# A change to a kernel

A Trainium2 kernel in raw Bass. Each change is traced through the code before it is run; then its result is given, and at the end why.

## The inputs

From the reference program:

~~~python
kernel_name = 'mk_dlrm_tower_d1_rec_r8_0ac960'
~~~

The reference program's inputs, by name, type and shape:

~~~text
dense_ctx: float32 [512, 16]
ids: int32 [512, 39]
tbl_0: float32 [125000, 16]
tbl_1: float32 [1250, 16]
tbl_2: float32 [12500, 16]
tbl_3: float32 [1000, 16]
tbl_4: float32 [1250, 16]
tbl_5: float32 [1250, 16]
tbl_6: float32 [1000, 16]
tbl_7: float32 [1000, 16]
tbl_8: float32 [12500, 16]
tbl_9: float32 [1000, 16]
tbl_10: float32 [12500, 16]
tbl_11: float32 [12500, 16]
tbl_12: float32 [125000, 16]
tbl_13: float32 [12500, 16]
tbl_14: float32 [1250, 16]
tbl_15: float32 [125000, 16]
tbl_16: float32 [12500, 16]
tbl_17: float32 [1000, 16]
tbl_18: float32 [12500, 16]
tbl_19: float32 [125000, 16]
tbl_20: float32 [1000, 16]
tbl_21: float32 [12500, 16]
tbl_22: float32 [12500, 16]
tbl_23: float32 [1250, 16]
tbl_24: float32 [125000, 16]
tbl_25: float32 [12500, 16]
tbl_26: float32 [1000, 16]
tbl_27: float32 [1000, 16]
tbl_28: float32 [12500, 16]
tbl_29: float32 [1250, 16]
tbl_30: float32 [1250, 16]
tbl_31: float32 [125000, 16]
tbl_32: float32 [1000, 16]
tbl_33: float32 [125000, 16]
tbl_34: float32 [12500, 16]
tbl_35: float32 [125000, 16]
tbl_36: float32 [1250, 16]
tbl_37: float32 [1000, 16]
tbl_38: float32 [125000, 16]
W_top1: float32 [272, 512]
b_top1: float32 [512]
W_top2: float32 [512, 256]
b_top2: float32 [256]
W_top3: float32 [256, 1]
L0_rec_w0: float32 [39, 39, 128]
L0_rec_w1: float32 [39, 64, 128]
L0_rec_w2: float32 [39, 64, 128]
L0_rec_b0: float32 [128]
L0_rec_b1: float32 [128]
L0_rec_b2: float32 [128]
~~~

## The kernel

This version passes the check below.

~~~python
import concourse.bass as bass
from concourse import mybir
from contextlib import ExitStack
BATCH, FIELDS, DIM = 512, 39, 16
PART = 128
OUT = 128
KEEP = OUT // 2
SUB = 32
N = DIM * SUB
CHUNKS = BATCH // SUB
BODY = 4
LOOPS = CHUNKS // BODY
BY = PART // SUB
GATHERS = -(-FIELDS // BY)
ROT = FIELDS // 2 + 1
ROT_PER_TILE = PART // FIELDS
T0 = -(-ROT // ROT_PER_TILE)
ROWS0 = ROT_PER_TILE * FIELDS
LAST0 = (ROT - (T0 - 1) * ROT_PER_TILE) * FIELDS
T1 = -(-FIELDS // 2)
WRAP = 2 * GATHERS
GT = 2
G0 = -(-T0 // GT)
G1 = T1 // GT
SPLIT = {0: (1,), 1: (2, 5, 8), 2: (2, 5, 8)}
WHOLE_CHUNK = G0 + 2 * G1 - sum(map(len, SPLIT.values()))
SPLIT_CHUNK = sum(map(len, SPLIT.values()))
WHOLE_SLOTS = 4
RAW_SLOTS = 2
PART_SLOTS = 4
LAG = 2
SECTION = 4
SECTIONS = T1 // SECTION
STORES = 5
H1, H2, DENSE = 512, 256, 16
def tower(nc, A, fields, out):
    fp32, fp32r, i32 = mybir.dt.float32, mybir.dt.float32r, mybir.dt.int32
    ALU, ACT = mybir.AluOpType, mybir.ActivationFunctionType
    RELU = ACT.Relu
    with ExitStack() as ctx:
        def sb(name, shape, dt=fp32):
            return ctx.enter_context(nc.sbuf_tensor(name, shape, dt))
        def bank(name):
            return ctx.enter_context(nc.psum_tensor(name, [PART, N], fp32))
        def sem(name):
            return ctx.enter_context(nc.semaphore(name))
        w0 = sb("w0", [PART, T0, OUT])
        w1 = sb("w1", [PART, T1, OUT])
        w2 = sb("w2", [PART, T1, OUT])
        w_high = sb("w_high", [PART, GT * SPLIT_CHUNK + 2, OUT], fp32r)
        w_low = sb("w_low", [PART, GT * SPLIT_CHUNK + 2, OUT], fp32r)
        wt3 = sb("wt3", [PART, H2 // PART])
        bias = sb("bias", [PART, 3])
        bt1 = sb("bt1", [PART, H1 // PART])
        bt2 = sb("bt2", [PART, H2 // PART])
        ident = sb("ident", [PART, PART])
        ids_all = sb("ids_all", [PART, CHUNKS, GATHERS], i32)
        base = sb("base", [PART, GATHERS], i32)
        rows_all = sb("rows_all", [PART, CHUNKS, GATHERS], i32)
        idx = sb("idx", [PART, GATHERS], i32)
        emb = sb("emb", [PART, GATHERS * DIM])
        xt = sb("xt", [PART, 2, PART])
        rot = sb("rot", [ROWS0, T0, N])
        rep = sb("rep", [ROWS0, N])
        bc = sb("bc", [PART, T1, N])
        whole = sb("whole", [PART, WHOLE_SLOTS, GT, N])
        raw = sb("raw", [PART, RAW_SLOTS, GT, N])
        high = sb("high", [PART, PART_SLOTS, GT, N], fp32r)
        low = sb("low", [PART, PART_SLOTS, GT, N], fp32r)
        stack_raw = sb("stack_raw", [PART, N])
        stack = sb("stack", [PART, N], fp32r)
        direct = [sb(f"direct{n}", [PART, 2, N]) for n in range(2)]
        halves = [sb(f"sum{n}", [PART, 2, n * SUB]) for n in (8, 4, 2)]
        logits = sb("logits", [PART, 2, BATCH])
        dense = sb("dense", [PART, BATCH // PART, DENSE])
        denseT = sb("denseT", [DENSE, BATCH])
        w0_rev = whole[:, 0:2].rearrange("p a b n -> p (a b n)")[:, 0:T0 * OUT].rearrange("p (t s) -> p t s", s=OUT)
        wt1 = bc[:, 0:2, :]
        wt1_dense = bc[0:DENSE, 2, :]
        wt2 = bc[:, 3:5, :].rearrange("p a (b n) -> p (a b) n", n=H2)
        h1 = whole[:, 0:2].rearrange("p a b n -> p (a b) n")
        h2 = whole[:, 2]
        y = whole[0:1, 3, 0]
        z = [bank(f"z{n}") for n in range(3)]
        xk = [bank(f"xk{n}") for n in range(2)]
        tp = bank("tp")
        top = [bank(f"top{n}") for n in range(2)]
        h1_banks = (top[0], top[1], tp, z[0])
        ids_in = sem("ids_in")
        w0_in = sem("w0_in")
        w12_in = sem("w12_in")
        small_in = sem("small_in")
        top_in = sem("top_in")
        ident_zero = sem("ident_zero")
        ident_ready = sem("ident_ready")
        w0_ready = sem("w0_ready")
        idx_ready = sem("idx_ready")
        gathered = sem("gathered")
        transposed = sem("transposed")
        xt_ready = sem("xt_ready")
        stored = sem("stored")
        rot_free = sem("rot_free")
        bc_free = sem("bc_free")
        rot_first = sem("rot_first")
        rot_rest = sem("rot_rest")
        bc_in = [sem(f"bc_in{n}") for n in range(SECTIONS)]
        whole_ready = sem("whole_ready")
        whole_free = sem("whole_free")
        raw_ready = sem("raw_ready")
        high_ready = sem("high_ready")
        low_ready = sem("low_ready")
        parts_free = sem("parts_free")
        stack_ready = sem("stack_ready")
        stack_high = sem("stack_high")
        stack_low = sem("stack_low")
        stack_free = sem("stack_free")
        w_split = sem("w_split")
        sp_step = sem("sp_step")
        z_read = [sem(f"z_read{n}") for n in range(3)]
        x_ready = [sem(f"x_ready{n}") for n in range(2)]
        direct_free = sem("direct_free")
        summed = sem("summed")
        dense_t = sem("dense_t")
        dense_ready = sem("dense_ready")
        h1_done = sem("h1_done")
        h1_ready = sem("h1_ready")
        h2_done = sem("h2_done")
        h2_ready = sem("h2_ready")
        y_done = sem("y_done")
        y_ready = sem("y_ready")
        written = sem("written")
        pool_step = sem("pool_step")
        block = ctx.enter_context(nc.Block())
        CHUNK_ROWS = (FIELDS + WRAP) * N
        STEP = [(1, g) for g in range(G1)] + [(0, g) for g in range(G0)] + [(2, g) for g in range(G1)]
        def is_split(layer, g):
            return g in SPLIT[layer]
        def number(layer, g, final):
            kind = is_split(layer, g)
            n = sum(is_split(*x) == kind for x in STEP[:STEP.index((layer, g))])
            first = sum(is_split(0, h) == kind for h in range(G0))
            return n + (0 if final and layer == 2 else first)
        def whole_at(c, layer, g, final=False):
            return c * WHOLE_CHUNK + number(layer, g, final)
        def split_at(c, layer, g, final=False):
            return c * SPLIT_CHUNK + number(layer, g, final)
        S0 = len(SPLIT[0])
        SPLIT_GROUPS = [x for x in STEP if is_split(*x)]
        PARTS_AT = {x: GT * n for n, x in enumerate(SPLIT_GROUPS)}
        FIRST_WHOLE = next(g for g in range(G0) if not is_split(0, g))
        def split_before(c):
            return c * SPLIT_CHUNK + (S0 + len(SPLIT[1]))
        ROWS = (ROWS0, PART, PART)
        HEAD = 1
        HEAD2 = 1
        split_weights = [(GT * n + u, (w0, w1, w2)[layer], GT * g + u)
                         for n, (layer, g) in enumerate(SPLIT_GROUPS) for u in range(GT)]
        split_weights += [(GT * SPLIT_CHUNK + n, w, T1 - 1) for n, w in enumerate((w1, w2))]
        @block.sync
        def _(sp):
            sp.dma_start(ids_all[:, :, :], A["ids"]).then_inc(ids_in, 16)
            sp.dma_start(base[:, :], A["base"]).then_inc(ids_in, 16)
            full = (T0 - 1) * ROWS0
            for src, dst in ((A["w0_fwd"], w0), (A["w0_rev"], w0_rev)):
                sp.dma_start(dst[0:ROWS0, 0:T0 - 1, :], src[0:full, :].rearrange("(t p) s -> p t s", p=ROWS0)).then_inc(w0_in, 16)
                sp.dma_start(dst[0:LAST0, T0 - 1, :], src[full:full + LAST0, :]).then_inc(w0_in, 16)
            for name, dst in (("L0_rec_w1", w1), ("L0_rec_w2", w2)):
                flat = A[name].rearrange("h k s -> (h k) s")
                body = (T1 - 1) * PART
                sp.dma_start(dst[:, 0:T1 - 1, :], flat[0:body, :].rearrange("(t p) s -> p t s", p=PART)).then_inc(w12_in, 16)
                for part in range(2):
                    sp.dma_start(dst[part * KEEP:(part + 1) * KEEP, T1 - 1, :], flat[body:body + KEEP, :]).then_inc(w12_in, 16)
            def load_rotations(at):
                for r in range(ROT_PER_TILE):
                    src = bass.AP(fields.tensor, at, [[N, FIELDS], [1, N]])
                    sp.dma_start(rep[r * FIELDS:(r + 1) * FIELDS, :], src).then_inc(rot_first, 16)
                for first, last, arrived in ((0, GT, rot_first), (GT, T0, rot_rest)):
                    for r in range(ROT_PER_TILE):
                        tiles = len(range(r + first * ROT_PER_TILE, min(ROT, last * ROT_PER_TILE), ROT_PER_TILE))
                        src = bass.AP(fields.tensor, at + (first * ROT_PER_TILE + r) * N, [[N, FIELDS], [ROT_PER_TILE * N, tiles], [1, N]])
                        sp.dma_start(rot[r * FIELDS:(r + 1) * FIELDS, first:first + tiles, :], src).then_inc(arrived, 16)
            def load_broadcasts(at, c):
                for n in range(SECTIONS):
                    sp.wait_ge(bc_free, c * SECTIONS + (n + 1))
                    for parity in range(2):
                        first = 2 * SECTION * n + parity
                        tiles = len(range(first, min(FIELDS, 2 * SECTION * (n + 1)), 2))
                        src = bass.AP(fields.tensor, at + first * N, [[0, KEEP], [2 * N, tiles], [1, N]])
                        sp.dma_start(bc[parity * KEEP:(parity + 1) * KEEP, SECTION * n:SECTION * n + tiles, :], src).then_inc(bc_in[n], 16)
                src = bass.AP(fields.tensor, at + (FIELDS - 1) * N, [[0, KEEP], [1, N]])
                sp.dma_start(bc[KEEP:PART, T1 - 1, :], src).then_inc(bc_in[SECTIONS - 1], 16)
            def body(i, last):
                for q in range(BODY):
                    c = i * BODY + q
                    load_broadcasts((i * BODY + q) * CHUNK_ROWS, c)
                    if q < BODY - 1 or not last:
                        sp.wait_ge(stored, (c + 2) * (16 * STORES))
                        sp.sem_inc(sp_step, 1)
                        sp.wait_ge(rot_free, c + 1)
                        sp.sem_inc(sp_step, 1)
                        load_rotations((c + 1) * CHUNK_ROWS)
            sp.wait_ge(stored, 16 * STORES)
            load_rotations(0)
            with sp.Fori(0, LOOPS - 1) as i:
                body(i, False)
            body(LOOPS - 1, True)
            sp.wait_ge(bc_free, (CHUNKS + 1) * SECTIONS)
            sp.dma_start(wt1[:, :, :], A["W_top1"][0:2 * OUT, :].rearrange("(t p) n -> p t n", p=PART)).then_inc(top_in, 16)
            sp.dma_start(wt1_dense[:, :], A["W_top1"][2 * OUT:2 * OUT + DENSE, :]).then_inc(top_in, 16)
            sp.dma_start(wt2[:, :, :], A["W_top2"].rearrange("(t p) n -> p t n", p=PART)).then_inc(top_in, 16)
            sp.wait_ge(y_ready, 1)
            sp.dma_start(out.rearrange("(a b) c -> a (b c)", a=1), y).then_inc(written, 16)
            sp.wait_ge(written, 16)
        @block.gpsimd
        def _(pool):
            pool.memset(ident[:, :], 0.0).then_inc(ident_zero, 1)
            pool.wait_ge(ident_zero, 1)
            pool.affine_select(out=ident[:, :], in_=ident[:, :], compare_op=ALU.not_equal, fill=1.0,
                               base=0, pattern=[[-1, PART]], channel_multiplier=1).then_inc(ident_ready, 1)
            pool.wait_ge(ids_in, 32)
            pool.tensor_tensor(rows_all[:, :, :], ids_all[:, :, :], base[:, None, :].to_broadcast([PART, CHUNKS, GATHERS]), ALU.add).then_inc(idx_ready, 1)
            def gather():
                for j in range(GATHERS):
                    pool.indirect_dma_start(emb[:, j * DIM:(j + 1) * DIM], None, A["tables"],
                                            bass.IndirectOffsetOnAxis(idx[:, j:j + 1], 0)).then_inc(gathered, 16)
            for c in range(2):
                pool.wait_ge(idx_ready, c + 1)
                if c:
                    pool.wait_ge(transposed, c)
                pool.tensor_copy(idx[:, :], rows_all[:, c, :]).then_inc(idx_ready, 1)
                pool.wait_ge(idx_ready, c + 2)
                gather()
            def body(i, last):
                for q in range(BODY):
                    c = i * BODY + q
                    if not (last and q >= BODY - 2):
                        pool.wait_ge(transposed, c + 2)
                        pool.sem_inc(pool_step, 1)
                        pool.tensor_copy(idx[:, :], rows_all[:, c + 2, :]).then_inc(idx_ready, 1)
                        pool.wait_ge(idx_ready, c + 4)
                        pool.sem_inc(pool_step, 1)
                        gather()
                    for layer in range(3):
                        pool.wait_ge(z_read[layer], c + 2)
                    src = direct[q % 2]
                    width = DIM
                    for n, dst in enumerate(halves + [logits[:, :, bass.ds(c * SUB, SUB)]]):
                        width //= 2
                        pool.wait_ge(summed, c * 4 + (n + 1))
                        if n == 1:
                            pool.sem_inc(direct_free, 1)
                        dst = dst[:, :, :]
                        pool.tensor_tensor(dst, src[:, :, 0:width * SUB], src[:, :, width * SUB:2 * width * SUB], ALU.add).then_inc(summed, 1)
                        src = dst
            pool.sem_inc(summed, 1)
            with pool.Fori(0, LOOPS - 1) as i:
                body(i, False)
            body(LOOPS - 1, True)
        @block.scalar
        def _(act):
            for layer in range(3):
                act.dma_start(bias[:, layer:layer + 1], A[f"L0_rec_b{layer}"].rearrange("(s a) -> s a", a=1)).then_inc(small_in, 16)
            act.dma_start(dense[:, :, :], A["dense_ctx"].rearrange("(j p) c -> p j c", p=PART)).then_inc(small_in, 16)
            with nc.allow_non_contiguous_dma(reason="small columns"):
                act.dma_start(wt3[:, :], A["W_top3"].rearrange("(t p) n -> p (t n)", p=PART)).then_inc(top_in, 16)
                act.dma_start(bt1[:, :], A["b_top1"].rearrange("(t p) -> p t", p=PART)).then_inc(top_in, 16)
                act.dma_start(bt2[:, :], A["b_top2"].rearrange("(t p) -> p t", p=PART)).then_inc(top_in, 16)
            def store(c, first=False):
                act.wait_ge(transposed, c + 1)
                if not first:
                    act.wait_ge(stored, c * (16 * STORES))
                head = PART // DIM
                rest = (GATHERS - head) * DIM
                act.activation(xt[:, 0, :], tp[:, 0:PART], ACT.Copy).then_inc(xt_ready, 1)
                act.activation(xt[0:rest, 1, :], tp[0:rest, PART:2 * PART], ACT.Copy).then_inc(xt_ready, 1)
                act.wait_ge(xt_ready, c * 2 + 2)
                at = c * CHUNK_ROWS
                turns = GATHERS * N
                for to, parts in ((0, BY), (FIELDS * N, 2)):
                    act.dma_start(bass.AP(fields.tensor, at + to, [[SUB, PART], [turns, parts], [1, SUB]]),
                                  xt[:, 0, 0:parts * SUB].rearrange("p (f b) -> p f b", b=SUB)).then_inc(stored, 16)
                    parts = min(parts, BY - 1)
                    act.dma_start(bass.AP(fields.tensor, at + (to + head * N), [[SUB, rest], [turns, parts], [1, SUB]]),
                                  xt[0:rest, 1, 0:parts * SUB].rearrange("p (f b) -> p f b", b=SUB)).then_inc(stored, 16)
                act.dma_start(bass.AP(fields.tensor, at + (FIELDS - 1) * N, [[SUB, DIM], [1, SUB]]),
                              xt[0:DIM, 1, (BY - 1) * SUB:PART]).then_inc(stored, 16)
            def kept(layer):
                act.activation(xk[layer][0:KEEP, :], z[layer][0:KEEP, :], RELU, bias=bias[0:KEEP, layer:layer + 1]).then_inc(x_ready[layer], 1)
                act.activation(xk[layer][KEEP:OUT, :], z[layer][0:KEEP, :], RELU, bias=bias[0:KEEP, layer:layer + 1]).then_inc(x_ready[layer], 1)
            def layer0_out(c, b):
                act.wait_ge(whole_free, whole_at(c, 0, G0 - 1) + (1 + WHOLE_SLOTS))
                act.wait_ge(stack_ready, c * 2 + 3)
                kept(0)
                act.wait_ge(direct_free, c + 2)
                act.activation(direct[b][0:KEEP, 0, :], z[0][KEEP:OUT, :], RELU, bias=bias[KEEP:OUT, 0:1]).then_inc(z_read[0], 1)
            def layer1_out(c, b):
                act.wait_ge(stack_free, c * 2 + 2)
                act.wait_ge(stack_ready, c * 2 + 2)
                kept(1)
                act.activation(direct[b][KEEP:OUT, 0, :], z[1][KEEP:OUT, :], RELU, bias=bias[KEEP:OUT, 1:2]).then_inc(z_read[1], 1)
            def layer2_out(c, b):
                act.wait_ge(stack_free, c * 2 + 3)
                act.activation(direct[b][:, 1, :], z[2][:, :], RELU, bias=bias[:, 2:3]).then_inc(z_read[2], 1)
            def high_part(count, k, layer):
                act.wait_ge(raw_ready, count + 1)
                act.wait_ge(parts_free, count + 1)
                m = ROWS[layer]
                act.activation(high[0:m, k % PART_SLOTS], raw[0:m, k % RAW_SLOTS], ACT.Copy).then_inc(high_ready, 1)
            def high_group(i, q, layer, g, final):
                high_part(split_at(i * BODY + q, layer, g, final), split_at(q, layer, g, final), layer)
            def stack_part(c, n):
                act.wait_ge(stack_ready, c * 2 + (n + 3))
                act.wait_ge(stack_free, c * 2 + (n + 1))
                act.activation(stack[:, :], stack_raw[:, :], ACT.Copy).then_inc(stack_high, 1)
            def body(i, last):
                for q in range(BODY):
                    c = i * BODY + q
                    final = last and q == BODY - 1
                    for g in SPLIT[1][HEAD:]:
                        high_group(i, q, 1, g, final)
                    stack_part(c, 0)
                    if not final:
                        for g in SPLIT[0]:
                            high_group(i, q, 0, g, final)
                    layer1_out(c, q % 2)
                    for g in SPLIT[2][:HEAD2]:
                        high_group(i, q, 2, g, final)
                    if not final:
                        layer0_out(c, (q + 1) % 2)
                    if not (last and q >= BODY - 2):
                        store(c + 2)
                    for g in SPLIT[2][HEAD2:]:
                        high_group(i, q, 2, g, final)
                    stack_part(c, 1)
                    if not final:
                        for g in SPLIT[1][:HEAD]:
                            high_group(i, q + 1, 1, g, final)
                    layer2_out(c, q % 2)
            act.wait_ge(small_in, 64)
            store(0, first=True)
            act.wait_ge(dense_t, 1)
            act.activation(denseT[:, :], top[0][0:DENSE, :], ACT.Copy).then_inc(dense_ready, 1)
            act.wait_ge(w12_in, 96)
            act.wait_ge(w0_ready, 2)
            for n, w, t in split_weights:
                m = ROWS0 if w is w0 else PART
                act.activation(w_high[0:m, n, :], w[0:m, t, :], ACT.Copy).then_inc(w_split, 1)
            for n in range(S0):
                high_part(n, n, 0)
            act.wait_ge(whole_free, G0 - S0 + WHOLE_SLOTS)
            kept(0)
            act.wait_ge(direct_free, 1)
            act.activation(direct[0][0:KEEP, 0, :], z[0][KEEP:OUT, :], RELU, bias=bias[KEEP:OUT, 0:1]).then_inc(z_read[0], 1)
            for g in SPLIT[1][:HEAD]:
                high_group(0, 0, 1, g, False)
            store(1)
            with act.Fori(0, LOOPS - 1) as i:
                body(i, False)
            body(LOOPS - 1, True)
            act.wait_ge(top_in, 16 * 6)
            act.wait_ge(whole_free, CHUNKS * WHOLE_CHUNK + WHOLE_SLOTS)
            for m in range(H1 // PART):
                act.wait_ge(h1_done, m + 1)
                act.activation(h1[:, m, :], h1_banks[m][:, :], RELU, bias=bt1[:, m:m + 1]).then_inc(h1_ready, 1)
            for m in range(H2 // PART):
                act.wait_ge(h2_done, m + 1)
                act.activation(h2[:, m, :], z[1 + m][:, :], RELU, bias=bt2[:, m:m + 1]).then_inc(h2_ready, 1)
            act.wait_ge(y_done, 1)
            act.activation(y, xk[0][0:1, :], ACT.Copy).then_inc(y_ready, 1)
        @block.vector
        def _(dve):
            dve.wait_ge(w0_in, 64)
            nc.vector.tensor_tensor(w0[0:ROWS0, 0:T0 - 1, :], w0[0:ROWS0, 0:T0 - 1, :], w0_rev[0:ROWS0, 0:T0 - 1, :], ALU.add).then_inc(w0_ready, 1)
            nc.vector.tensor_tensor(w0[0:LAST0, T0 - 1, :], w0[0:LAST0, T0 - 1, :], w0_rev[0:LAST0, T0 - 1, :], ALU.add).then_inc(w0_ready, 1)
            dve.sem_inc(whole_free, WHOLE_SLOTS)
            dve.sem_inc(low_ready, RAW_SLOTS)
            dve.sem_inc(parts_free, PART_SLOTS)
            dve.sem_inc(stack_ready, 2)
            dve.sem_inc(stack_low, 1)
            dve.sem_inc(stack_free, 1)
            dve.sem_inc(bc_free, SECTIONS)
            dve.sem_inc(direct_free, 2)
            dve.wait_ge(w12_in, 96)
            dve.wait_ge(w_split, len(split_weights))
            for n, w, t in split_weights:
                m = ROWS0 if w is w0 else PART
                nc.vector.tensor_tensor(w_low[0:m, n, :], w[0:m, t, :], w_high[0:m, n, :], ALU.subtract).then_inc(w_split, 1)
            dve.wait_ge(w0_ready, 2)
            def layer0_products(whole_count, whole_k, split_count, split_k, fills):
                dve.wait_ge(rot_first, fills * (32 * ROT_PER_TILE))
                w = n = 0
                for g in range(G0):
                    if g == 1:
                        dve.wait_ge(rot_rest, fills * (16 * ROT_PER_TILE))
                    tiles = slice(GT * g, GT * g + GT)
                    twice = rep[:, None, :].to_broadcast([ROWS0, GT, N])
                    if is_split(0, g):
                        dve.wait_ge(low_ready, split_count + (n + 1))
                        nc.vector.tensor_tensor(raw[0:ROWS0, (split_k + n) % RAW_SLOTS], rot[:, tiles, :], twice, ALU.mult).then_inc(raw_ready, 1)
                        n += 1
                        continue
                    dve.wait_ge(whole_free, whole_count + (w + 1))
                    slot = (whole_k + w) % WHOLE_SLOTS
                    w += 1
                    if g < G0 - 1:
                        ins = nc.vector.tensor_tensor(whole[0:ROWS0, slot], rot[:, tiles, :], twice, ALU.mult)
                    else:
                        ins = nc.vector.tensor_tensor(whole[0:LAST0, slot, 0], rot[0:LAST0, T0 - 1, :], rep[0:LAST0, :], ALU.mult)
                    ins.then_inc(whole_ready, 1)
                for n in range(S0):
                    low_part(split_count + n, split_k + n, 0)
            def low_part(count, k, layer):
                m = ROWS[layer]
                dve.wait_ge(high_ready, count + 1)
                nc.vector.tensor_tensor(low[0:m, k % PART_SLOTS], raw[0:m, k % RAW_SLOTS], high[0:m, k % PART_SLOTS], ALU.subtract).then_inc(low_ready, 1)
            def field_products(i, q, layer, final, hook):
                c = i * BODY + q
                pending = []
                x = xk[layer - 1]
                dve.wait_ge(x_ready[layer - 1], c * 2 + 2)
                for g in range(G1):
                    if layer == 1 and g % (SECTION // GT) == 0:
                        n = g // (SECTION // GT)
                        dve.wait_ge(bc_in[n], (c + 1) * (32 if n < SECTIONS - 1 else 48))
                    if is_split(layer, g):
                        k = split_at(q, layer, g, final)
                        dve.wait_ge(low_ready, split_at(c, layer, g, final) + 1)
                        nc.vector.tensor_tensor(raw[:, k % RAW_SLOTS], bc[:, GT * g:GT * g + GT, :],
                                                x[:, None, :].to_broadcast([PART, GT, N]), ALU.mult).then_inc(raw_ready, 1)
                        pending.append(g)
                    else:
                        count = whole_at(c, layer, g, final)
                        dve.wait_ge(whole_free, count + 1)
                        slot = whole_at(q, layer, g, final) % WHOLE_SLOTS
                        if g < G1 - 1:
                            ins = nc.vector.tensor_tensor(whole[:, slot], bc[:, GT * g:GT * g + GT, :],
                                                          x[:, None, :].to_broadcast([PART, GT, N]), ALU.mult)
                        else:
                            ins = nc.vector.tensor_tensor(whole[:, slot, 0], bc[:, T1 - 2, :], x[:, :], ALU.mult)
                        ins.then_inc(whole_ready, 1)
                    if g == 0:
                        hook()
                    if pending and g - pending[0] >= LAG:
                        h = pending.pop(0)
                        low_part(split_at(c, layer, h, final), split_at(q, layer, h, final), layer)
                    if layer == 2 and g and g % (SECTION // GT) == 0:
                        release(c, g - 1, final)
                dve.wait_ge(stack_low, c * 2 + layer)
                nc.vector.tensor_tensor(stack_raw[:, :], bc[:, T1 - 1, :], x[:, :], ALU.mult).then_inc(stack_ready, 1)
                for h in pending:
                    low_part(split_at(c, layer, h, final), split_at(q, layer, h, final), layer)
                dve.wait_ge(stack_high, c * 2 + layer)
                nc.vector.tensor_tensor(stack[KEEP:PART, :], stack_raw[KEEP:PART, :], stack[KEEP:PART, :], ALU.subtract).then_inc(stack_low, 1)
                if layer == 2:
                    dve.wait_ge(stack_ready, c * 2 + 4)
                    dve.sem_inc(bc_free, 1)
            def release(c, g, final):
                for h in (g - 1, g):
                    if h < g and is_split(2, h) == is_split(2, g):
                        continue
                    if is_split(2, h):
                        dve.wait_ge(raw_ready, split_at(c, 2, h, final) + 1)
                    else:
                        dve.wait_ge(whole_ready, whole_at(c, 2, h, final) + 1)
                dve.sem_inc(bc_free, 1)
            def body(i, last):
                for q in range(BODY):
                    c = i * BODY + q
                    final = last and q == BODY - 1
                    field_products(i, q, 1, final, lambda: None)
                    def rotations_read():
                        dve.wait_ge(whole_ready, whole_at(c, 0, G0 - 1) + 1)
                        if S0:
                            dve.wait_ge(raw_ready, split_before(c) + S0)
                        dve.sem_inc(rot_free, 1)
                    if not final:
                        layer0_products(whole_at(c, 0, FIRST_WHOLE), whole_at(q, 0, FIRST_WHOLE),
                                        split_before(c), split_before(q), c + 2)
                    field_products(i, q, 2, final, (lambda: None) if final else rotations_read)
            layer0_products(0, 0, 0, 0, 1)
            dve.wait_ge(whole_ready, G0 - S0)
            dve.sem_inc(rot_free, 1)
            with dve.Fori(0, LOOPS - 1) as i:
                body(i, False)
            body(LOOPS - 1, True)
        @block.tensor
        def _(pe):
            def transposes(c, first=False):
                pe.wait_ge(gathered, (c + 1) * (16 * GATHERS))
                if not first:
                    pe.wait_ge(xt_ready, c * 2)
                nc.tensor.transpose(tp[:, 0:PART], emb[:, 0:PART], ident[:, :])
                rest = GATHERS * DIM - PART
                nc.tensor.transpose(tp[0:rest, PART:2 * PART], emb[:, PART:PART + rest], ident[:, :]).then_inc(transposed, 1)
            def split_group(count, k, layer, g):
                pe.wait_ge(low_ready, count + (1 + RAW_SLOTS))
                m, k = ROWS[layer], k % PART_SLOTS
                for u in range(GT):
                    n, out_z = PARTS_AT[layer, g] + u, z[layer][:, :]
                    nc.tensor.matmul(out_z, w_high[0:m, n, :], high[0:m, k, u], start=(g == 0 and u == 0), stop=False)
                    nc.tensor.matmul(out_z, w_low[0:m, n, :], high[0:m, k, u], start=False, stop=False)
                    ins = nc.tensor.matmul(out_z, w_high[0:m, n, :], low[0:m, k, u], start=False, stop=False)
                ins.then_inc(parts_free, 1)
            def layer0(whole_count, whole_k, split_count, split_k, c):
                pe.wait_ge(z_read[0], c + 1)
                w = n = 0
                for g in range(G0):
                    if is_split(0, g):
                        split_group(split_count + n, split_k + n, 0, g)
                        n += 1
                        continue
                    slot = (whole_k + w) % WHOLE_SLOTS
                    pe.wait_ge(whole_ready, whole_count + (w + 1))
                    w += 1
                    for t in range(GT * g, min(T0, GT * g + GT)):
                        k = ROWS0 if t < T0 - 1 else LAST0
                        ins = nc.tensor.matmul(z[0][:, :], w0[0:k, t, :], whole[0:k, slot, t - GT * g], start=(t == 0), stop=(t == T0 - 1))
                    ins.then_inc(whole_free, 1)
            def fields_layer(i, q, layer, w, final):
                c = i * BODY + q
                out_z = z[layer][:, :]
                pe.wait_ge(z_read[layer], c + 1)
                for g in range(G1):
                    if is_split(layer, g):
                        split_group(split_at(c, layer, g, final), split_at(q, layer, g, final), layer, g)
                    else:
                        pe.wait_ge(whole_ready, whole_at(c, layer, g, final) + 1)
                        slot = whole_at(q, layer, g, final) % WHOLE_SLOTS
                        for t in range(GT * g, min(T1 - 1, GT * g + GT)):
                            ins = nc.tensor.matmul(out_z, w[:, t, :], whole[:, slot, t - GT * g], start=(t == 0), stop=False)
                        ins.then_inc(whole_free, 1)
                n = GT * SPLIT_CHUNK + layer - 1
                pe.wait_ge(stack_low, c * 2 + (layer + 1))
                nc.tensor.matmul(out_z, w_high[:, n, :], stack[:, :], start=False, stop=False)
                nc.tensor.matmul(out_z, w_low[:, n, :], stack[:, :], start=False, stop=True).then_inc(stack_free, 1)
            def body(i, last):
                for q in range(BODY):
                    c = i * BODY + q
                    final = last and q == BODY - 1
                    fields_layer(i, q, 1, w1, final)
                    if not final:
                        layer0(whole_at(c, 0, FIRST_WHOLE), whole_at(q, 0, FIRST_WHOLE), split_before(c), split_before(q), c + 1)
                    if not (last and q >= BODY - 2):
                        transposes(c + 2)
                    fields_layer(i, q, 2, w2, final)
            for layer in range(3):
                pe.sem_inc(z_read[layer], 1)
            pe.wait_ge(ident_ready, 1)
            pe.wait_ge(small_in, 64)
            for j in range(BATCH // PART):
                ins = nc.tensor.transpose(top[0][0:DENSE, j * PART:(j + 1) * PART], dense[:, j, :], ident[:, :])
            ins.then_inc(dense_t, 1)
            transposes(0, first=True)
            pe.wait_ge(w0_ready, 2)
            pe.wait_ge(w12_in, 96)
            pe.wait_ge(w_split, 2 * len(split_weights))
            layer0(0, 0, 0, 0, 0)
            transposes(1)
            with pe.Fori(0, LOOPS - 1) as i:
                body(i, False)
            body(LOOPS - 1, True)
            pe.wait_ge(top_in, 16 * 6)
            pe.wait_ge(dense_ready, 1)
            pe.wait_ge(xt_ready, 2 * CHUNKS)
            pe.wait_ge(z_read[0], CHUNKS + 1)
            for m in range(H1 // PART):
                nc.tensor.matmul(h1_banks[m][:, :], wt1_dense[:, m * PART:(m + 1) * PART], denseT[:, :], start=True, stop=False)
            for at, width, chunks in ((0, BATCH - SUB, CHUNKS - 1), (BATCH - SUB, SUB, CHUNKS)):
                pe.wait_ge(summed, chunks * 4 + 1)
                for m in range(H1 // PART):
                    for t in range(2):
                        ins = nc.tensor.matmul(h1_banks[m][:, at:at + width], wt1[:, t, m * PART:(m + 1) * PART], logits[:, t, at:at + width],
                                               start=False, stop=(chunks == CHUNKS and t == 1))
                    if chunks == CHUNKS:
                        ins.then_inc(h1_done, 1)
            for layer in (1, 2):
                pe.wait_ge(z_read[layer], CHUNKS + 1)
            for t in range(H1 // PART):
                pe.wait_ge(h1_ready, t + 1)
                for m in range(H2 // PART):
                    ins = nc.tensor.matmul(z[1 + m][:, :], wt2[:, t, m * PART:(m + 1) * PART], h1[:, t, :], start=(t == 0), stop=(t == H1 // PART - 1))
                    if t == H1 // PART - 1:
                        ins.then_inc(h2_done, 1)
            pe.wait_ge(stack_ready, CHUNKS * 2 + 2)
            for t in range(H2 // PART):
                pe.wait_ge(h2_ready, t + 1)
                ins = nc.tensor.matmul(xk[0][0:1, :], wt3[:, t:t + 1], h2[:, t, :], start=(t == 0), stop=(t == H2 // PART - 1))
            ins.then_inc(y_done, 1)
def kernel(**inputs):
    import numpy as _np
    import concourse.bacc as _bacc
    from concourse import mybir as _mybir
    from concourse.bass_utils import run_bass_kernel_spmd as _run
    nc = _bacc.Bacc("TRN2", target_bir_lowering=False, num_devices=1)
    given = {k: _np.ascontiguousarray(v) for k, v in inputs.items() if k not in ("L0_rec_w0", "ids") and not k.startswith("tbl_")}
    tables = [_np.asarray(inputs[f"tbl_{f}"]) for f in range(FIELDS)]
    given["tables"] = _np.concatenate(tables, axis=0)
    starts = [0]
    for t in tables:
        starts.append(starts[-1] + t.shape[0])
    ids = _np.zeros((BY * GATHERS, BATCH), _np.int32)
    ids[0:FIELDS] = _np.asarray(inputs["ids"]).T
    given["ids"] = _np.ascontiguousarray(ids.reshape(BY, GATHERS, CHUNKS, SUB).transpose(0, 3, 2, 1).reshape(PART, CHUNKS, GATHERS))
    base = _np.zeros(BY * GATHERS, _np.int32)
    base[0:FIELDS] = starts[0:FIELDS]
    given["base"] = _np.repeat(base.reshape(BY, GATHERS), SUB, axis=0)
    w0 = _np.asarray(inputs["L0_rec_w0"])
    r, i = _np.arange(ROT)[:, None], _np.arange(FIELDS)[None, :]
    j = (i + r) % FIELDS
    given["w0_fwd"] = _np.ascontiguousarray(w0[i + 0 * r, j].reshape(ROT * FIELDS, OUT))
    rev = w0[j, i + 0 * r].reshape(ROT * FIELDS, OUT).copy()
    rev[0:FIELDS] = 0
    given["w0_rev"] = rev
    arrays, aps = {}, {}
    for name, a in given.items():
        arrays["in_" + name] = a
        aps[name] = nc.dram_tensor("in_" + name, a.shape, _mybir.dt.from_np(a.dtype), kind="ExternalInput").ap()
    fields = nc.dram_tensor("fields", (CHUNKS * (FIELDS + WRAP) * N,), _mybir.dt.float32).ap()
    out = nc.dram_tensor("out_y", (BATCH, 1), _mybir.dt.float32, kind="ExternalOutput").ap()
    tower(nc, aps, fields, out)
    result = _run(nc, [arrays], core_ids=[0])
    return result.results[0]["out_y"]
~~~

## The check

Each version is built for the chip and then run in the instruction-level simulator with its race detector on. The run must end, and the outputs must be finite and agree with the reference within bounds. A version can fail by a data race, a semaphore race, a deadlock, NaN or inf, wrong values, a read of memory that it has not written, or a refusal by the build. The simulator fills memory that was never written with NaN and refuses most reads of bytes that still belong to an earlier tile. The race detector takes semaphore waits and drains, with what follows from them, as order. Queue order serves between TensorE's matmuls and transposes, except in the row-tile case below; on another engine it does not order a compute instruction's write after an earlier compute instruction's read, whatever the distance. It also counts as data races, when nothing orders them, two engines on one PSUM bank and 32-partition quadrant, reads included; two matmuls from different row tiles of one tiling mode into one bank and quadrant; and two Pool instructions in which different Q7 cores both read or both write the same 16 partitions, the cores being counted from each operand's start partition. A wait on an engine's compute instruction covers its earlier compute instructions. Most reads of SBUF or PSUM bytes last written under another tensor's name are refused, padding included.

## Change 1, to the kernel above

~~~diff
--- before.py
+++ after.py
@@ -152,6 +152,7 @@
             return c * SPLIT_CHUNK + (S0 + len(SPLIT[1]))
         ROWS = (ROWS0, PART, PART)
         HEAD = 1
+        AHEAD = 6
         HEAD2 = 1
         split_weights = [(GT * n + u, (w0, w1, w2)[layer], GT * g + u)
                          for n, (layer, g) in enumerate(SPLIT_GROUPS) for u in range(GT)]
@@ -231,8 +232,16 @@
                 pool.wait_ge(idx_ready, c + 2)
                 gather()
             def body(i, last):
+                def stack_part(c, q, n):
+                    pool.wait_ge(stack_high, c * 2 + (n + 1))
+                    pool.wait_ge(summed, c * 4 + 1)
+                    pool.wait_ge(gathered, CHUNKS * 16 * GATHERS if last and q + n >= BODY - 2 else (c + (n + 2)) * (16 * GATHERS))
+                    pool.tensor_tensor(stack[KEEP:PART, :], stack_raw[KEEP:PART, :], stack[KEEP:PART, :], ALU.subtract).then_inc(stack_low, 1)
+                    pool.wait_ge(stack_low, c * 2 + (n + 2))
+                    pool.sem_inc(pool_step, 1)
                 for q in range(BODY):
                     c = i * BODY + q
+                    stack_part(c, q, 0)
                     if not (last and q >= BODY - 2):
                         pool.wait_ge(transposed, c + 2)
                         pool.sem_inc(pool_step, 1)
@@ -240,6 +249,7 @@
                         pool.wait_ge(idx_ready, c + 4)
                         pool.sem_inc(pool_step, 1)
                         gather()
+                    stack_part(c, q, 1)
                     for layer in range(3):
                         pool.wait_ge(z_read[layer], c + 2)
                     src = direct[q % 2]
@@ -327,11 +337,11 @@
                         high_group(i, q, 2, g, final)
                     if not final:
                         layer0_out(c, (q + 1) % 2)
-                    if not (last and q >= BODY - 2):
-                        store(c + 2)
                     for g in SPLIT[2][HEAD2:]:
                         high_group(i, q, 2, g, final)
                     stack_part(c, 1)
+                    if not (last and q >= BODY - 2):
+                        store(c + 2)
                     if not final:
                         for g in SPLIT[1][:HEAD]:
                             high_group(i, q + 1, 1, g, final)
@@ -449,8 +459,6 @@
                 nc.vector.tensor_tensor(stack_raw[:, :], bc[:, T1 - 1, :], x[:, :], ALU.mult).then_inc(stack_ready, 1)
                 for h in pending:
                     low_part(split_at(c, layer, h, final), split_at(q, layer, h, final), layer)
-                dve.wait_ge(stack_high, c * 2 + layer)
-                nc.vector.tensor_tensor(stack[KEEP:PART, :], stack_raw[KEEP:PART, :], stack[KEEP:PART, :], ALU.subtract).then_inc(stack_low, 1)
                 if layer == 2:
                     dve.wait_ge(stack_ready, c * 2 + 4)
                     dve.sem_inc(bc_free, 1)
@@ -516,11 +524,13 @@
                         k = ROWS0 if t < T0 - 1 else LAST0
                         ins = nc.tensor.matmul(z[0][:, :], w0[0:k, t, :], whole[0:k, slot, t - GT * g], start=(t == 0), stop=(t == T0 - 1))
                     ins.then_inc(whole_free, 1)
-            def fields_layer(i, q, layer, w, final):
+            def fields_layer(i, q, layer, w, final, gathers=False):
                 c = i * BODY + q
                 out_z = z[layer][:, :]
                 pe.wait_ge(z_read[layer], c + 1)
                 for g in range(G1):
+                    if gathers and g == AHEAD:
+                        transposes(c + 2)
                     if is_split(layer, g):
                         split_group(split_at(c, layer, g, final), split_at(q, layer, g, final), layer, g)
                     else:
@@ -540,9 +550,7 @@
                     fields_layer(i, q, 1, w1, final)
                     if not final:
                         layer0(whole_at(c, 0, FIRST_WHOLE), whole_at(q, 0, FIRST_WHOLE), split_before(c), split_before(q), c + 1)
-                    if not (last and q >= BODY - 2):
-                        transposes(c + 2)
-                    fields_layer(i, q, 2, w2, final)
+                    fields_layer(i, q, 2, w2, final, not (last and q >= BODY - 2))
             for layer in range(3):
                 pe.sem_inc(z_read[layer], 1)
             pe.wait_ge(ident_ready, 1)
~~~

### Trace

1. Hunks in order.
 - Constant `AHEAD = 6`.
 - Pool gains `stack_part(c, q, n)`: it waits `stack_high`, `summed`, `gathered`, subtracts into `stack[KEEP:PART]`, increments `stack_low`, waits for it and increments `pool_step`. It is called before and after the gather.
 - ACT: `store(c + 2)` moves behind the layer 2 high groups and `stack_part(c, 1)`.
 - DVE: the `stack_high` wait and the subtract go.
 - PE: `fields_layer` takes `gathers` and calls `transposes(c + 2)` at g == 6.
 - PE body: the separate `transposes` call goes, and the flag is passed instead.

2. Constants. FIELDS 39, GATHERS 10, ROT 20, T0 7, G0 4, T1 20, G1 10, CHUNKS 16, LOOPS 4. SPLIT_CHUNK is 7 and WHOLE_CHUNK is 4+20-7 = 17. Layer 2 has whole groups 0,1,3,4,6,7,9 and split groups 2,5,8. Group 6 exists, so the transposes are issued for every flagged chunk.

3. `stack_low` counts. DVE gives 1 at the start and Pool gives 1 per subtract. After subtract (c,n) the value is 2c+n+2, and Pool waits for exactly that. PE waits `c * 2 + (layer + 1)`: 2 and 3 for c=0, 32 and 33 for c=15. DVE waits `c * 2 + layer`, the previous subtract. The last value is 1+32 = 33, so the counts fit.

4. Can Pool's first increment mix with DVE's initial one? Pool first waits `stack_high` >= 1. ACT gives that after `stack_ready` >= 3, which needs DVE's first stack product, issued after `dve.sem_inc(stack_low, 1)`. Later, Pool's increment to 2c+3 needs `stack_high` 2c+2, for which ACT waits `stack_free` 2c+2, given by PE after its own wait on 2c+2. Each wait has one possible meeting.

5. `gathered` counts, 160 per gather set. At (c,0) the sets 0..c+1 are issued and the wait is (c+2)*160. At (c,1) set c+2 has been added and the wait is (c+3)*160. First trip: 320, then 480. c=7: 1440, then 1600. Last loop: q=0 gives 14 and 15 sets, q=1 n=0 gives 15, and q=1 n=1 onward gives 16 = 2560. c=13 issued the sixteenth set, so no wait exceeds what was issued. Each is the full count of the gathers issued so far.

6. Pool neighbours. The subtract starts at partition 64, so core 0 serves 64-79 there, while core 4 serves them in the adds, which start at 0. Do they meet unordered? Before the subtract stands `summed >= c*4+1`, which is 1 plus all four adds of each earlier chunk. After it stands the `stack_low` wait, ahead of `tensor_copy(idx)` or the next add. The idx copy is closed by `idx_ready >= c+4` before the second subtract, and the gathers by `gathered`. The prologue's memset, select and table add are covered by the `idx_ready` waits. The GPSIMD page says consecutive Pool instructions are no barrier between cores; here every switch of start partition has its wait.

7. Who still holds `stack_raw` when DVE overwrites it, now that the DVE wait on `stack_high` is gone? ACT reads all of it and Pool reads the upper half. DVE waits `stack_low >= c*2+layer`, Pool's previous subtract, which itself followed `stack_high`. Both readers are covered.

8. `stack` itself. ACT writes all of it after `stack_free >= c*2+n+1`, from PE's last read, and PE had waited for Pool's subtract. Pool modifies it after `stack_high`, and PE reads after `stack_low`. The chain is complete.

9. Did the removed wait carry other orders? `raw` reuse rests on `low_ready`, whose low part waited `high_ready`. `whole` uses `whole_free`. `xk` rewrites use `stack_ready` 2c+3 and 2c+2, both at or after the last DVE read. The final `bc_free` waits `stack_ready` 2c+4, the product that reads tile 19, which also covers groups 8 and 9. The tail load of weights over `bc` keeps its wait of 85.

10. Legality. Pool operands are all SBUF, 64 partitions starting at 64, 512 columns, with fp32 and fp32r inputs and fp32r output. The Trainium skill does not speak of fp32r on Pool. Both are 4-byte floats and the elementwise path computes in fp32; only a builder restriction could object. No PSUM operand is involved.

11. Cycle question for chunk c. Pool's (c,0) needs the adds of c-1, which need `layer2_out(c-1)`, in ACT's previous body. That needs PE's layer 2 of c-1, which needs Pool's (c-1,1), queued before those adds. No loop. ACT `layer0_out(c)` waits `direct_free` c+2, from the adds of c-1, also earlier in Pool's queue.

12. PE at g == 6 waits `gathered` (c+3)*160 and `xt_ready` 2(c+2). The gather follows Pool's (c,0) and `transposed` c+2, which came from PE's body c-1 (from `transposes(1)` for c=0). `xt_ready` comes from `store(c+1)` in ACT's body c-1, or `store(1)` in the prologue. All lie behind.

13. ACT now waits on g=5, g=8 and stack part 1 before the store. Could DVE be stuck behind PE stalled at 6? By then PE has freed wholes 0,1,3,4; DVE needs three slots for 6,7,9 out of four. Group 8's high slot is the one of layer 1 group 8, already released. DVE therefore reaches its stack product and ACT reaches the store. `store(c+2)` waits `transposed` c+3, given by PE at g == 6, which needs only high g=5, issued earlier on ACT.

14. Is the later store late for its reader? Sync in body c waits `stored` (c+2)*80, i.e. `store(c+1)` from body c-1. The broadcasts of c+1 were covered by that same wait. `store(c+2)` is first needed in sync's body c+1. ACT's following high group needs DVE's next body, fed by broadcasts of c+1, not by this store.

15. `tp` and accumulation. The transposes write bank `tp` while z[2]'s group is open in another bank, so no `has_written` bits are cleared there. ACT's reads of `tp` sit between `transposed` c+3 and `xt_ready`. `emb` is refilled only after `transposed`. The tail use of `tp` waits `xt_ready` 32.

16. Weighing. No count, order or cycle fails. The riskiest new access is Pool's in-place subtract on partitions 64-127, next to whole-width Pool instructions. It is closed by `pool.wait_ge(summed, c * 4 + 1)` before and `pool.wait_ge(stack_low, c * 2 + (n + 2))` after. The residual doubt is fp32r output on Pool. The forecast is that the version will pass.

Verdict before the run: it passes the check (chance of passing: 87 in 100).

### Result

The version passed the check.

## Why change 1 passed

A near version failed with a data race:

~~~text
RaceCondition: Serialization hazard (Pool instruction with Q7 core 4 reading SBUF partitions 64-79 then Pool instruction with Q7 core 0 reading SBUF partitions 64-79): the earlier instruction completes at semaphore $109 >= 480 and engine Pool has only waited for $109 >= 320 when the current instruction issues; two Q7 cores both reading, or both writing, the same 16 SBUF partitions at the same time can corrupt data and hang the Pool engine (seen on trn2 hardware). Make the Pool engine wait for the earlier instruction's completion before it issues the current one.
Earlier instruction:
[cut]
~~~

From that version to this one:

~~~diff
--- before.py
+++ after.py
@@ -23,5 +23,5 @@
 G0 = -(-T0 // GT)
 G1 = T1 // GT
-SPLIT = {0: (1,2), 1: (2, 5, 8), 2: (2, 5, 8)}
+SPLIT = {0: (1,), 1: (2, 5, 8), 2: (2, 5, 8)}
 WHOLE_CHUNK = G0 + 2 * G1 - sum(map(len, SPLIT.values()))
 SPLIT_CHUNK = sum(map(len, SPLIT.values()))
@@ -233,7 +233,8 @@
                 gather()
             def body(i, last):
-                def stack_part(c, n):
+                def stack_part(c, q, n):
                     pool.wait_ge(stack_high, c * 2 + (n + 1))
                     pool.wait_ge(summed, c * 4 + 1)
+                    pool.wait_ge(gathered, CHUNKS * 16 * GATHERS if last and q + n >= BODY - 2 else (c + (n + 2)) * (16 * GATHERS))
                     pool.tensor_tensor(stack[KEEP:PART, :], stack_raw[KEEP:PART, :], stack[KEEP:PART, :], ALU.subtract).then_inc(stack_low, 1)
                     pool.wait_ge(stack_low, c * 2 + (n + 2))
@@ -241,5 +242,5 @@
                 for q in range(BODY):
                     c = i * BODY + q
-                    stack_part(c, 0)
+                    stack_part(c, q, 0)
                     if not (last and q >= BODY - 2):
                         pool.wait_ge(transposed, c + 2)
@@ -249,5 +250,5 @@
                         pool.sem_inc(pool_step, 1)
                         gather()
-                    stack_part(c, 1)
+                    stack_part(c, q, 1)
                     for layer in range(3):
                         pool.wait_ge(z_read[layer], c + 2)
~~~

The easiest place to break is Pool's second subtract. Its operands start at partition 64, so Q7 core 0 reads partitions 64-79. Just before it, `gather()` issues indirect DMAs whose offsets `idx[:, j:j + 1]` start at partition 0, so core 4 reads the same partitions. The message states the rule: Pool must wait for the earlier instruction's completion.

The line that keeps it right is the `pool.wait_ge(gathered, ...)` in `stack_part`. For c=0, n=1 it asks for 3 × 160 = 480. The near version lacks this line, and its message says 480 was needed while only 320 had been waited for. That 320 fits `pool.wait_ge(transposed, 2)`, because PE waited 320 before those transposes. The listing of the pair is cut, so gather set 2 against subtract (0,1) is likely, not proven.

No other wait there reaches 480. `stack_high` 2 follows PE's layer 1, while PE waits on 480 only at g == 6 of layer 2. `summed` 1 is the initial increment. In the last loop the count is held at 2560 once all 16 sets are issued, so the wait cannot hang. In the kernel before the change DVE did this subtract, and Pool had no compute operand starting at 64. `SPLIT` also differs between the two versions, but it does not touch this pair.

The trace in hindsight. The forecast was right. Steps 5 and 6 decided it: the counts 320 then 480, core 0 against core 4, and "the gathers by `gathered`". The near run confirms that this wait is needed. Step 16 names `summed` and `stack_low` for the riskiest access and leaves out `gathered`, though step 6 has it.

Step 13 is false where it says PE at g == 6 "needs only high g=5". It also needs ACT's high part of group 2, the low parts of groups 2 and 5, whole groups 0, 1, 3 and 4, `gathered` (c+3)*160 and `xt_ready` 2(c+2). All of these come without `store(c+2)`, so its conclusion stands. The doubt in step 10 about fp32r output on Pool is settled for the build and the simulator; a chip was not run.

To carry over. When a Pool compute instruction that reads from a nonzero start partition is placed after gathers whose offsets start at partition 0, check that Pool is ordered behind the full count of every gather issued so far, as here by its own wait, and that this count stays reachable in the last trips.
